# Graph-convolution kernel: half-quad aggregation windows of 24 nodes, and a rebalanced node prologue across the Scalar, Vector and Tensor engines

A Trainium2 kernel in raw Bass, reviewed for correctness before it was run.

## The reference

~~~python
import numpy as np
import jax
import jax.numpy as jnp
def _softmax(x, axis=-1):
    return jax.nn.softmax(x, axis=axis)
def _gelu(x):
    return jax.nn.gelu(x, approximate=True)
def _silu(x):
    return jax.nn.silu(x)
def _sigmoid(x):
    return jax.nn.sigmoid(x)
def _layernorm(x, axis=-1, eps=1e-05):
    m = jnp.mean(x, axis=axis, keepdims=True)
    v = jnp.var(x, axis=axis, keepdims=True)
    return (x - m) / jnp.sqrt(v + eps)
def _scatter_add(tgt, idx, src, axis=0):
    return tgt.at[idx].add(src)
def _segment_sum(src, seg, n):
    return jax.ops.segment_sum(src, seg, n)
kernel_name = 'mk_gnn_preln_d1_gnn_r32_c66ab1'
def setup_inputs(seed: int=0):
    np.random.seed(seed)
    _w = jnp.asarray
    def _rec_inputs():
        import jax
        import jax.numpy as jnp
        _gk = jax.random.key(seed)
        x = -0.000202 + 1 * jax.random.normal(jax.random.fold_in(_gk, 1), (3125, 128), jnp.float32)
        _s = jax.random.randint(jax.random.fold_in(_gk, 2), (25000,), 0, 3125, jnp.int32)
        _d = jax.random.randint(jax.random.fold_in(_gk, 3), (25000,), 0, 3125, jnp.int32)
        _loop = jnp.arange(3125, dtype=jnp.int32)
        src = jnp.concatenate([_s, _d, _loop])
        dst = jnp.concatenate([_d, _s, _loop])
        _o = jnp.argsort(dst, stable=True)
        src = src[_o]
        dst = dst[_o]
        edge_attr_10 = jax.random.uniform(jax.random.fold_in(_gk, 12), (53125, 10), jnp.float32, 0.0, 1)
        edge_attr_4 = 0.00109026 + 0.999989 * jax.random.normal(jax.random.fold_in(_gk, 13), (53125, 4), jnp.float32)
        node_vec1 = jax.random.uniform(jax.random.fold_in(_gk, 14), (3125, 1), jnp.float32, 0.0, 1)
        return (x, src, dst, edge_attr_10, edge_attr_4, node_vec1)
    x, src, dst, edge_attr_10, edge_attr_4, node_vec1 = _rec_inputs()
    def _L0_gnn_setup():
        import math
        import jax
        import jax.numpy as jnp
        import numpy as np
        MUL = 32
        N_NODES = 50000
        N_EDGES = 25000
        N_BASIS = 10
        N_HID = 100
        NUM_NEIGHBORS = 16.0
        def _fctp(x0, x1, attr, W0, W1):
            inv = 1.0 / math.sqrt(W0.shape[0])
            o0 = attr * (x0 @ W0) * inv
            o1 = attr[:, :, None] * jnp.einsum('nud,uw->nwd', x1, W1) * inv
            return (o0, o1)
        def _forward(node_input, node_attr, edge_attr, edge_length_embedded, W_sc0, W_sc1, W_l10, W_l11, W_l20, W_l21, W_fc1, W_fc2, edge_src, edge_dst):
            N = node_input.shape[0]
            x0 = node_input[:, :MUL]
            x1 = node_input[:, MUL:].reshape(N, MUL, 3)
            s0, s1 = _fctp(x0, x1, node_attr, W_sc0, W_sc1)
            y0, y1 = _fctp(x0, x1, node_attr, W_l10, W_l11)
            h = jax.nn.silu(edge_length_embedded @ W_fc1 * (1.0 / math.sqrt(N_BASIS)))
            w = h @ W_fc2 * (1.0 / math.sqrt(N_HID))
            w1, w2, w3, w4 = (w[:, 0 * MUL:1 * MUL], w[:, 1 * MUL:2 * MUL], w[:, 2 * MUL:3 * MUL], w[:, 3 * MUL:4 * MUL])
            x0s = y0[edge_src]
            x1s = y1[edge_src]
            ea0 = edge_attr[:, :1]
            ea1 = edge_attr[:, 1:]
            mid0a = w1 * x0s * ea0
            mid0b = w4 * jnp.einsum('eum,em->eu', x1s, ea1) * (1.0 / math.sqrt(3.0))
            mid1a = (w2 * x0s)[:, :, None] * ea1[:, None, :]
            mid1b = w3[:, :, None] * x1s * ea0[:, None, :]
            E = edge_attr.shape[0]
            edge_features = jnp.concatenate([mid0a, mid0b, mid1a.reshape(E, -1), mid1b.reshape(E, -1)], axis=1)
            agg = jax.ops.segment_sum(edge_features, edge_dst, num_segments=N)
            agg = agg * (1.0 / math.sqrt(NUM_NEIGHBORS))
            m0 = agg[:, :2 * MUL]
            m1 = agg[:, 2 * MUL:].reshape(N, 2 * MUL, 3)
            z0, z1 = _fctp(m0, m1, node_attr, W_l20, W_l21)
            c_s = math.sin(math.pi / 8.0)
            c_x = math.cos(math.pi / 8.0)
            out0 = c_s * s0 + c_x * z0
            out1 = c_s * s1 + c_x * z1
            return jnp.concatenate([out0, out1.reshape(N, -1)], axis=1)
        key = jax.random.key(seed)
        ks = jax.random.split(key, 14)
        return {'node_input': jax.random.normal(ks[0], (N_NODES, 4 * MUL), jnp.float32), 'node_attr': jnp.ones((N_NODES, 1), jnp.float32), 'edge_src': jax.random.randint(ks[1], (N_EDGES,), 0, N_NODES, dtype=jnp.int32), 'edge_dst': jax.random.randint(ks[2], (N_EDGES,), 0, N_NODES, dtype=jnp.int32), 'edge_attr': jax.random.normal(ks[3], (N_EDGES, 4), jnp.float32), 'edge_length_embedded': jax.random.uniform(ks[4], (N_EDGES, N_BASIS), dtype=jnp.float32), 'W_sc0': jax.random.normal(ks[5], (MUL, MUL), jnp.float32), 'W_sc1': jax.random.normal(ks[6], (MUL, MUL), jnp.float32), 'W_l10': jax.random.normal(ks[7], (MUL, MUL), jnp.float32), 'W_l11': jax.random.normal(ks[8], (MUL, MUL), jnp.float32), 'W_l20': jax.random.normal(ks[9], (2 * MUL, MUL), jnp.float32), 'W_l21': jax.random.normal(ks[10], (2 * MUL, MUL), jnp.float32), 'W_fc1': jax.random.normal(ks[11], (N_BASIS, N_HID), jnp.float32), 'W_fc2': jax.random.normal(ks[12], (N_HID, 4 * MUL), jnp.float32)}
    _L0_gnn_all = _L0_gnn_setup()
    _L0_gnn_in = {k: v for k, v in _L0_gnn_all.items() if k in ('W_sc0', 'W_sc1', 'W_l10', 'W_l11', 'W_l20', 'W_l21', 'W_fc1', 'W_fc2')}
    del _L0_gnn_all
    return {'x': x, 'src': src, 'dst': dst, 'edge_attr_10': edge_attr_10, 'edge_attr_4': edge_attr_4, 'node_vec1': node_vec1, 'L0_gnn_W_sc0': _L0_gnn_in['W_sc0'], 'L0_gnn_W_sc1': _L0_gnn_in['W_sc1'], 'L0_gnn_W_l10': _L0_gnn_in['W_l10'], 'L0_gnn_W_l11': _L0_gnn_in['W_l11'], 'L0_gnn_W_l20': _L0_gnn_in['W_l20'], 'L0_gnn_W_l21': _L0_gnn_in['W_l21'], 'L0_gnn_W_fc1': _L0_gnn_in['W_fc1'], 'L0_gnn_W_fc2': _L0_gnn_in['W_fc2']}
def reference(x, src, dst, edge_attr_10, edge_attr_4, node_vec1, L0_gnn_W_sc0, L0_gnn_W_sc1, L0_gnn_W_l10, L0_gnn_W_l11, L0_gnn_W_l20, L0_gnn_W_l21, L0_gnn_W_fc1, L0_gnn_W_fc2):
    import jax
    import jax.numpy as jnp
    def _L0_gnn_ref(node_input, node_attr, edge_src, edge_dst, edge_attr, edge_length_embedded, W_sc0, W_sc1, W_l10, W_l11, W_l20, W_l21, W_fc1, W_fc2):
        import math
        import jax
        import jax.numpy as jnp
        import numpy as np
        MUL = 32
        N_NODES = 50000
        N_EDGES = 25000
        N_BASIS = 10
        N_HID = 100
        NUM_NEIGHBORS = 16.0
        def _fctp(x0, x1, attr, W0, W1):
            inv = 1.0 / math.sqrt(W0.shape[0])
            o0 = attr * (x0 @ W0) * inv
            o1 = attr[:, :, None] * jnp.einsum('nud,uw->nwd', x1, W1) * inv
            return (o0, o1)
        def _forward(node_input, node_attr, edge_attr, edge_length_embedded, W_sc0, W_sc1, W_l10, W_l11, W_l20, W_l21, W_fc1, W_fc2, edge_src, edge_dst):
            N = node_input.shape[0]
            x0 = node_input[:, :MUL]
            x1 = node_input[:, MUL:].reshape(N, MUL, 3)
            s0, s1 = _fctp(x0, x1, node_attr, W_sc0, W_sc1)
            y0, y1 = _fctp(x0, x1, node_attr, W_l10, W_l11)
            h = jax.nn.silu(edge_length_embedded @ W_fc1 * (1.0 / math.sqrt(N_BASIS)))
            w = h @ W_fc2 * (1.0 / math.sqrt(N_HID))
            w1, w2, w3, w4 = (w[:, 0 * MUL:1 * MUL], w[:, 1 * MUL:2 * MUL], w[:, 2 * MUL:3 * MUL], w[:, 3 * MUL:4 * MUL])
            x0s = y0[edge_src]
            x1s = y1[edge_src]
            ea0 = edge_attr[:, :1]
            ea1 = edge_attr[:, 1:]
            mid0a = w1 * x0s * ea0
            mid0b = w4 * jnp.einsum('eum,em->eu', x1s, ea1) * (1.0 / math.sqrt(3.0))
            mid1a = (w2 * x0s)[:, :, None] * ea1[:, None, :]
            mid1b = w3[:, :, None] * x1s * ea0[:, None, :]
            E = edge_attr.shape[0]
            edge_features = jnp.concatenate([mid0a, mid0b, mid1a.reshape(E, -1), mid1b.reshape(E, -1)], axis=1)
            agg = jax.ops.segment_sum(edge_features, edge_dst, num_segments=N)
            agg = agg * (1.0 / math.sqrt(NUM_NEIGHBORS))
            m0 = agg[:, :2 * MUL]
            m1 = agg[:, 2 * MUL:].reshape(N, 2 * MUL, 3)
            z0, z1 = _fctp(m0, m1, node_attr, W_l20, W_l21)
            c_s = math.sin(math.pi / 8.0)
            c_x = math.cos(math.pi / 8.0)
            out0 = c_s * s0 + c_x * z0
            out1 = c_s * s1 + c_x * z1
            return jnp.concatenate([out0, out1.reshape(N, -1)], axis=1)
        return _forward(node_input, node_attr, edge_attr, edge_length_embedded, W_sc0, W_sc1, W_l10, W_l11, W_l20, W_l21, W_fc1, W_fc2, edge_src, edge_dst)
    h = jnp.maximum(_layernorm(x, axis=-1), 0.0)
    x = x + _L0_gnn_ref(h, node_vec1, src, dst, edge_attr_4, edge_attr_10, L0_gnn_W_sc0, L0_gnn_W_sc1, L0_gnn_W_l10, L0_gnn_W_l11, L0_gnn_W_l20, L0_gnn_W_l21, L0_gnn_W_fc1, L0_gnn_W_fc2)
    return x
_drawn_inputs = setup_inputs
def setup_inputs(seed=0):
    import zlib
    import numpy as np
    out = dict(_drawn_inputs(seed))
    spreads = {}
    factors = {}
    for name, (base, spread) in spreads.items():
        noise = np.random.default_rng([zlib.crc32(name.encode()), seed]).standard_normal(out[name].shape)
        drawn = base * np.exp(spread * noise) if base else spread * noise
        out[name] = jnp.asarray(drawn.astype(out[name].dtype))
    for name, factor in factors.items():
        out[name] = (out[name] * factor).astype(out[name].dtype)
    return out
~~~

## The kernel before

This version passed the check below.

~~~python
import math
from contextlib import ExitStack
import concourse.bass as bass
from concourse import mybir
P = 128
NODES, FEAT, MUL = 3125, 128, 32
EDGES, BASIS, HID = 53125, 10, 100
CHUNKS = -(-NODES // P)
NP = CHUNKS * P
TQ = 4
QE = TQ * P
QUADS = -(-EDGES // QE)
BODY = 8
SLOTS = 4
TURNS = QUADS // BODY
TILES = QUADS * TQ
WIN = 48
NK = 4
AHEAD = 2
LN_EPS = 1e-5
ROUND_UP = 0.51
assert QUADS % BODY == 0 and BODY % SLOTS == 0 and SLOTS % 2 == 0
C_SELF = math.sin(math.pi / 8) / math.sqrt(MUL)
C_AGG = (math.cos(math.pi / 8) / math.sqrt(2 * MUL) / math.sqrt(16.0)
         / math.sqrt(HID) / math.sqrt(MUL))
C_DOT = C_AGG / math.sqrt(3.0)
C_FC1 = 1.0 / math.sqrt(BASIS)
BATCHES = [(0, 4), (4, 8), (12, 8), (20, 5)]
GROUPS = [(c, min(4, CHUNKS - c)) for c in range(0, CHUNKS, 4)]
W_IN, W_SELF, W_AGG, W_DOT = 0, 128, 256, 384
W_COLS = W_DOT + 3 * 64
C_IDENT, C_IOTA = 0, 128
C_COLS = C_IOTA + WIN
def edge_conv_program(nc, x, attr, node_w, consts, fc1_w, fc2_w, src_idx, dst_tiles, dst_quads,
                      edge_at, lengths, y_table, out):
    f32, i32 = mybir.dt.float32, mybir.dt.int32
    ALU = mybir.AluOpType
    ACT = mybir.ActivationFunctionType
    AX = mybir.AxisListType
    ctx = ExitStack()
    with ctx:
        def sb(name, shape, dt=f32):
            return ctx.enter_context(nc.sbuf_tensor(name, shape, dt))
        def pb(name):
            return ctx.enter_context(nc.psum_tensor(name, [P, 512], f32))
        def sem(name):
            return ctx.enter_context(nc.semaphore(name))
        x_sb = sb("x_sb", [P, CHUNKS, FEAT])
        attr_sb = sb("attr_sb", [P, CHUNKS])
        stats = sb("stats", [P, CHUNKS, 6])
        m_sum = sb("m_sum", [P, CHUNKS])
        m_diff = sb("m_diff", [P, CHUNKS])
        v_sum = sb("v_sum", [P, CHUNKS])
        m_sq = sb("m_sq", [P, CHUNKS])
        mean = sb("mean", [P, CHUNKS])
        var = sb("var", [P, CHUNKS])
        std = sb("std", [P, CHUNKS])
        rstd = sb("rstd", [P, CHUNKS])
        xn = sb("xn", [P, CHUNKS, FEAT])
        h_t = sb("h_t", [P, CHUNKS, P])
        y_sb = xn
        w_sb = sb("w_sb", [P, W_COLS])
        c_sb = sb("c_sb", [P, C_COLS])
        ones = sb("ones", [P, P])
        fc1_sb = sb("fc1_sb", [BODY * BASIS, BODY, HID])
        fc2_sb = sb("fc2_sb", [HID, P])
        len_sb = sb("len_sb", [BODY * BASIS, (TURNS + 1) * QE])
        idx_sb = sb("idx_sb", [P, TILES + AHEAD * TQ], i32)
        idx_now = sb("idx_now", [P, SLOTS, TQ], i32)
        dst_sb = sb("dst_sb", [P, TILES + TQ], i32)
        dst_rel = sb("dst_rel", [P, TILES + TQ])
        ea_sb = sb("ea_sb", [P, TILES + TQ, NK])
        dq_sb = sb("dq_sb", [QUADS, QE], i32)
        q_min = sb("q_min", [QUADS, 1])
        q_max = sb("q_max", [QUADS, 1])
        q_span = sb("q_span", [QUADS, 1])
        diag = sb("diag", [QUADS, 2, QUADS])
        base_row = sb("base_row", [1, QUADS], i32)
        span_top = sb("span_top", [P, 1])
        rounds_sb = sb("rounds_sb", [P, 1], i32)
        h_sb = sb("h_sb", [HID, 2, QE])
        y_src = sb("y_src", [P, SLOTS, TQ, FEAT])
        prod = sb("prod", [P, 2, TQ, 2, FEAT])
        sel = sb("sel", [P, 2, TQ, NK, WIN])
        agg = sb("agg", [P, NK, NP])
        fc1_ps = [pb(f"fc1_ps{i}") for i in range(2)]
        w_ps = [pb(f"w_ps{i}") for i in range(2)]
        agg_ps = pb("agg_ps")
        self_ps = pb("self_ps")
        win_ps = pb("win_ps")
        s_x = [sem(f"s_x{i}") for i in range(len(BATCHES))]
        s_attr = sem("s_attr")
        s_nw = sem("s_nw")
        s_const = sem("s_const")
        s_fc = sem("s_fc")
        s_idx = sem("s_idx")
        s_dst = sem("s_dst")
        s_dq = sem("s_dq")
        s_ea = sem("s_ea")
        s_len = sem("s_len")
        s_ones = sem("s_ones")
        s_zero = sem("s_zero")
        s_chain = sem("s_chain")
        s_diag = sem("s_diag")
        s_win = sem("s_win")
        s_rounds = sem("s_rounds")
        s_var = sem("s_var")
        s_std = sem("s_std")
        s_xn = sem("s_xn")
        s_xt = sem("s_xt")
        s_ht = sem("s_ht")
        s_y = sem("s_y")
        s_ysb = sem("s_ysb")
        s_table = sem("s_table")
        s_self = sem("s_self")
        s_skip = sem("s_skip")
        s_wscaled = sem("s_wscaled")
        idx_staged = sem("idx_staged")
        y_free = sem("y_free")
        quads_begun = sem("quads_begun")
        gathered = [sem(f"gathered{j}") for j in range(SLOTS)]
        fc1_done = sem("fc1_done")
        silu_done = sem("silu_done")
        fc2_done = sem("fc2_done")
        sel_done = sem("sel_done")
        prod_a_done = sem("prod_a_done")
        prod_b_done = sem("prod_b_done")
        agg_done = sem("agg_done")
        summed = sem("summed")
        moved = sem("moved")
        s_o = sem("s_o")
        s_osb = sem("s_osb")
        s_out = sem("s_out")
        ident = c_sb[:, C_IDENT:C_IDENT + P]
        iota = c_sb[:, C_IOTA:C_IOTA + WIN]
        x_rows = x.rearrange("(c p) f -> p c f", p=P)
        y_rows = y_table.rearrange("(c p) f -> p c f", p=P)
        out_rows = out.rearrange("(c p) f -> p c f", p=P)
        block = ctx.enter_context(nc.Block())
        @block.sync
        def _(sp):
            for i, (c, n) in enumerate(BATCHES):
                sp.dma_start(x_sb[:, c:c + n, :], x_rows[:, c:c + n, :]).then_inc(s_x[i], 16)
                if i == 0:
                    sp.dma_start(c_sb[:, :], consts).then_inc(s_const, 16)
                    sp.dma_start(w_sb[:, :], node_w).then_inc(s_nw, 16)
                    sp.dma_start(attr_sb[:, :], attr).then_inc(s_attr, 16)
            sp.dma_start(fc1_sb[:, :, :], fc1_w).then_inc(s_fc, 16)
            sp.dma_start(fc2_sb[:, :], fc2_w).then_inc(s_fc, 16)
            sp.dma_start(idx_sb[:, :], src_idx).then_inc(s_idx, 16)
            sp.dma_start(ea_sb[:, :, :], edge_at).then_inc(s_ea, 16)
            sp.dma_start(len_sb[:, :], lengths).then_inc(s_len, 16)
            for g, (c, n) in enumerate(GROUPS):
                sp.wait_ge(s_ysb, g + 1)
                sp.dma_start(y_rows[:, c:c + n, :], y_sb[:, c:c + n, :]).then_inc(s_table, 16)
            for g, (c, n) in enumerate(GROUPS):
                sp.wait_ge(s_osb, g + 1)
                sp.dma_start(out_rows[:, c:c + n, :], x_sb[:, c:c + n, :]).then_inc(s_out, 16)
            sp.wait_ge(s_out, 16 * len(GROUPS))
        @block.gpsimd
        def _(pool):
            nc.gpsimd.memset(ones[:, :], 1.0).then_inc(s_ones, 1)
            nc.gpsimd.memset(agg[:, :, :], 0.0).then_inc(s_zero, 1)
            pool.wait_ge(s_rounds, 1)
            rounds = nc.gpsimd.value_load(rounds_sb[0:1, 0:1], min_val=1, max_val=NP)
            pool.wait_ge(s_table, 16 * len(GROUPS))
            with nc.gpsimd.Fori(0, rounds) as r:
                with nc.gpsimd.Fori(0, TURNS) as b:
                    for j in range(BODY):
                        step = r * QUADS + b * BODY + j
                        pool.wait_ge(idx_staged, step + 1)
                        pool.wait_ge(y_free, step + 1)
                        pool.sem_inc(quads_begun, 1)
                        for t in range(TQ):
                            pool.indirect_dma_start(
                                y_src[:, j % SLOTS, t, :], None, y_table[:, :],
                                bass.IndirectOffsetOnAxis(idx_now[:, j % SLOTS, t:t + 1], 0),
                            ).then_inc(gathered[j % SLOTS], 16)
        @block.scalar
        def _(act):
            act.dma_start(dq_sb[:, :], dst_quads).then_inc(s_dq, 16)
            act.dma_start(dst_sb[:, :], dst_tiles).then_inc(s_dst, 16)
            for i, (c, n) in enumerate(BATCHES):
                act.wait_ge(s_var, i + 1)
                nc.scalar.activation(std[:, c:c + n], var[:, c:c + n], ACT.Sqrt).then_inc(s_std, 1)
            act.wait_ge(s_attr, 16)
            ng = len(GROUPS)
            for g in range(ng + 1):
                if g < ng:
                    c, n = GROUPS[g]
                    act.wait_ge(s_xt, g + 1)
                    nc.scalar.activation(h_t[:, c:c + n, :], fc1_ps[g % 2][:, 0:n * P],
                                         ACT.Relu).then_inc(s_ht, 1)
                if g:
                    c, n = GROUPS[g - 1]
                    act.wait_ge(s_y, g)
                    for k in range(n):
                        last = nc.scalar.mul(y_sb[:, c + k, :], w_ps[(g - 1) % 2][:, k * P:(k + 1) * P],
                                             attr_sb[:, c + k:c + k + 1])
                    last.then_inc(s_ysb, 1)
            def stage(q_col, slot):
                nc.scalar.copy(idx_now[:, slot, :], idx_sb[:, q_col]).then_inc(idx_staged, 1)
            def silu(i):
                nc.scalar.activation(h_sb[:, i, :], fc1_ps[i][0:HID, :], ACT.Silu,
                                     scale=C_FC1).then_inc(silu_done, 1)
            act.wait_ge(s_idx, 16)
            for q in range(AHEAD):
                stage(slice(q * TQ, (q + 1) * TQ), q)
            act.wait_ge(fc1_done, 1)
            silu(0)
            act.wait_ge(s_rounds, 1)
            rounds = nc.scalar.value_load(rounds_sb[0:1, 0:1], min_val=1, max_val=NP)
            with nc.scalar.Fori(0, rounds) as r:
                with nc.scalar.Fori(0, TURNS) as b:
                    for j in range(BODY):
                        step = r * QUADS + b * BODY + j
                        act.wait_ge(y_free, step + AHEAD + 1)
                        stage(bass.ds((b * BODY + j + AHEAD) * TQ, TQ), (j + AHEAD) % SLOTS)
                        act.wait_ge(fc1_done, step + 2)
                        silu((j + 1) % 2)
        @block.vector
        def _(dve):
            links = [0]
            def link(ins):
                links[0] += 1
                ins.then_inc(s_chain, 1)
                dve.wait_ge(s_chain, links[0])
            dve.wait_ge(s_dq, 16)
            nc.vector.tensor_reduce(q_min[:, :], dq_sb[:, :], AX.X, ALU.min).then_inc(s_chain, 1)
            nc.vector.tensor_reduce(q_max[:, :], dq_sb[:, :], AX.X, ALU.max).then_inc(s_chain, 1)
            links[0] += 2
            dve.wait_ge(s_chain, links[0])
            link(nc.vector.tensor_tensor(q_span[:, :], q_max[:, :], q_min[:, :], ALU.subtract))
            dve.wait_ge(s_const, 16)
            nc.vector.tensor_scalar(diag[:, 0, :], ident[0:QUADS, 0:QUADS], q_min[:, 0:1], None, ALU.mult)
            nc.vector.tensor_scalar(diag[:, 1, :], ident[0:QUADS, 0:QUADS], q_span[:, 0:1], None,
                                    ALU.mult).then_inc(s_diag, 1)
            def normalise(i):
                c, n = BATCHES[i]
                cs = slice(c, c + n)
                dve.wait_ge(s_x[i], 16)
                for k in range(c, c + n):
                    last = nc.vector.bn_stats(stats[:, k, :], x_sb[:, k, :])
                link(last)
                m0, v0, m1, v1 = (stats[:, cs, k] for k in (1, 2, 4, 5))
                nc.vector.tensor_tensor(m_diff[:, cs], m0, m1, ALU.subtract)
                nc.vector.tensor_tensor(m_sum[:, cs], m0, m1, ALU.add)
                link(nc.vector.tensor_tensor(v_sum[:, cs], v0, v1, ALU.add))
                nc.vector.tensor_scalar(mean[:, cs], m_sum[:, cs], 0.5, None, ALU.mult)
                nc.vector.tensor_scalar(v_sum[:, cs], v_sum[:, cs], 1.0 / FEAT, LN_EPS, ALU.mult, ALU.add)
                link(nc.vector.scalar_tensor_tensor(m_sq[:, cs], m_diff[:, cs], 0.25, m_diff[:, cs],
                                                    ALU.mult, ALU.mult))
                nc.vector.tensor_tensor(var[:, cs], m_sq[:, cs], v_sum[:, cs], ALU.add).then_inc(s_var, 1)
                dve.wait_ge(s_std, i + 1)
                link(nc.vector.reciprocal(rstd[:, cs], std[:, cs]))
                for k in range(c, c + n):
                    nc.vector.tensor_scalar(xn[:, k, :], x_sb[:, k, :], mean[:, k:k + 1], rstd[:, k:k + 1],
                                            ALU.subtract, ALU.mult).then_inc(s_xn, 1)
            normalise(0)
            normalise(1)
            dve.wait_ge(s_win, 1)
            nc.vector.tensor_copy(base_row[:, :], win_ps[0:1, 0:QUADS])
            link(nc.vector.tensor_reduce(span_top[:, :], win_ps[:, QUADS:2 * QUADS], AX.X, ALU.max))
            nc.vector.tensor_scalar(rounds_sb[:, :], span_top[:, :], 1.0 / WIN, ROUND_UP,
                                    ALU.mult, ALU.add).then_inc(s_rounds, 1)
            normalise(2)
            normalise(3)
            dve.wait_ge(s_dst, 16)
            nc.vector.tensor_tensor(
                dst_rel[:, 0:TILES].rearrange("p (q t) -> p q t", t=TQ),
                dst_sb[:, 0:TILES].rearrange("p (q t) -> p q t", t=TQ),
                win_ps[:, 0:QUADS].unsqueeze(2).to_broadcast([P, QUADS, TQ]), ALU.subtract)
            link(nc.vector.tensor_tensor(dst_rel[:, TILES:], dst_sb[:, TILES:],
                                         win_ps[:, 0:1].to_broadcast([P, TQ]), ALU.subtract))
            link(nc.vector.tensor_scalar(dst_rel[:, TILES:], dst_rel[:, TILES:], float(WIN), None,
                                         ALU.subtract))
            dve.wait_ge(s_nw, 16)
            nc.vector.tensor_scalar(w_sb[:, W_SELF:W_AGG], w_sb[:, W_SELF:W_AGG], C_SELF, None,
                                    ALU.mult).then_inc(s_wscaled, 1)
            nc.vector.tensor_scalar(w_sb[:, W_AGG:W_DOT], w_sb[:, W_AGG:W_DOT], C_AGG, None, ALU.mult)
            for lo, hi, scale in ((0, 32, C_AGG), (32, 64, C_DOT), (64, 128, C_DOT)):
                last = nc.vector.tensor_scalar(w_sb[lo:hi, W_DOT:], w_sb[lo:hi, W_DOT:], scale, None,
                                               ALU.mult)
            last.then_inc(s_wscaled, 1)
            def build_sel(col, i):
                for t in range(TQ):
                    last = nc.vector.scalar_tensor_tensor(
                        sel[:, i, t, :, :],
                        iota.unsqueeze(1).to_broadcast([P, NK, WIN]),
                        dst_rel[:, bass.ds(col + t, 1)],
                        ea_sb[:, bass.ds(col + t, 1), :].rearrange("p o k -> p (o k)").unsqueeze(2)
                        .to_broadcast([P, NK, WIN]),
                        ALU.is_equal, ALU.mult)
                last.then_inc(sel_done, 1)
            dve.wait_ge(s_ea, 16)
            build_sel(0, 0)
            for g, (c, n) in enumerate(GROUPS):
                dve.wait_ge(s_self, g + 1)
                ps = (agg_ps, self_ps)[g % 2]
                for k in range(n):
                    last = nc.vector.scalar_tensor_tensor(
                        x_sb[:, c + k, :], ps[:, k * P:(k + 1) * P], attr_sb[:, c + k:c + k + 1],
                        x_sb[:, c + k, :], ALU.mult, ALU.add)
                last.then_inc(s_skip, 1)
            dve.sem_inc(y_free, SLOTS)
            dve.sem_inc(summed, 1)
            dve.wait_ge(s_zero, 1)
            rounds = nc.vector.value_load(rounds_sb[0:1, 0:1], min_val=1, max_val=NP)
            with nc.vector.Fori(0, rounds) as r:
                with nc.vector.Fori(0, TURNS) as b:
                    for j in range(BODY):
                        i = j % 2
                        quad = b * BODY + j
                        step = r * QUADS + quad
                        base = nc.vector.value_load(base_row[0:1, bass.ds(quad, 1)],
                                                    min_val=0, max_val=NP - WIN)
                        dve.wait_ge(fc2_done, step + 1)
                        use = (r * TURNS + b) * (BODY // SLOTS) + j // SLOTS + 1
                        dve.wait_ge(gathered[j % SLOTS], use * (16 * TQ))
                        w = w_ps[i][:, :].rearrange("p (t k u) -> p t k u", t=TQ, k=4)
                        y = y_src[:, j % SLOTS, :, :].rearrange("p t (k u) -> p t k u", k=4)
                        pr = prod[:, i, :, :, :].rearrange("p t a (k u) -> p t a k u", k=4)
                        nc.vector.tensor_tensor(
                            pr[:, :, :, 0, :], w[:, :, 0:2, :],
                            y[:, :, 0:1, :].to_broadcast([P, TQ, 2, MUL]), ALU.mult)
                        nc.vector.tensor_tensor(
                            pr[:, :, 0, 1:4, :], w[:, :, 2:3, :].to_broadcast([P, TQ, 3, MUL]),
                            y[:, :, 1:4, :], ALU.mult).then_inc(prod_a_done, 1)
                        last = nc.vector.tensor_tensor(
                            pr[:, :, 1, 1:4, :], w[:, :, 3:4, :].to_broadcast([P, TQ, 3, MUL]),
                            y[:, :, 1:4, :], ALU.mult)
                        last.then_inc(prod_b_done, 1)
                        build_sel((quad + 1) * TQ, (j + 1) % 2)
                        dve.wait_ge(prod_b_done, step + 1)
                        dve.sem_inc(y_free, 1)
                        dve.wait_ge(agg_done, step + 1)
                        dve.wait_ge(summed, step + 1)
                        here = agg[:, :, bass.ds(base, WIN)]
                        nc.vector.tensor_tensor(
                            here, here, agg_ps[:, 0:NK * WIN].rearrange("p (k n) -> p k n", k=NK),
                            ALU.add).then_inc(summed, 1)
                dve.wait_ge(sel_done, (r + 1) * QUADS + 1)
                nc.vector.tensor_scalar(dst_rel[:, :], dst_rel[:, :], float(WIN), None,
                                        ALU.subtract).then_inc(moved, 1)
                nc.vector.tensor_scalar(base_row[:, :], base_row[:, :], float(WIN), float(NP - WIN),
                                        ALU.add, ALU.min).then_inc(moved, 1)
                dve.wait_ge(moved, (r + 1) * 2)
            for g, (c, n) in enumerate(GROUPS):
                dve.wait_ge(s_o, g + 1)
                for k in range(n):
                    last = nc.vector.scalar_tensor_tensor(
                        x_sb[:, c + k, :], w_ps[g % 2][:, k * P:(k + 1) * P],
                        attr_sb[:, c + k:c + k + 1], x_sb[:, c + k, :], ALU.mult, ALU.add)
                last.then_inc(s_osb, 1)
        @block.tensor
        def _(pe):
            pe.wait_ge(s_ones, 1)
            pe.wait_ge(s_diag, 1)
            nc.tensor.matmul(win_ps[:, 0:2 * QUADS], ones[0:QUADS, :],
                             diag[:, :, :].rearrange("q a n -> q (a n)"),
                             start=True, stop=True).then_inc(s_win, 1)
            pe.wait_ge(s_const, 16)
            pe.wait_ge(s_nw, 16)
            ng = len(GROUPS)
            for g in range(ng + 1):
                if g < ng:
                    c, n = GROUPS[g]
                    if g >= 2:
                        pe.wait_ge(s_ht, g - 1)
                    for k in range(n):
                        pe.wait_ge(s_xn, c + k + 1)
                        last = nc.tensor.transpose(fc1_ps[g % 2][:, k * P:(k + 1) * P], xn[:, c + k, :],
                                                   ident)
                    last.then_inc(s_xt, 1)
                if g:
                    c, n = GROUPS[g - 1]
                    pe.wait_ge(s_ht, g)
                    if g >= 3:
                        pe.wait_ge(s_ysb, g - 2)
                    for k in range(n):
                        last = nc.tensor.matmul(w_ps[(g - 1) % 2][:, k * P:(k + 1) * P], h_t[:, c + k, :],
                                                w_sb[:, W_IN:W_IN + P], start=True, stop=True)
                    last.then_inc(s_y, 1)
            def fc1(col, group, i):
                nc.tensor.matmul(fc1_ps[i][0:HID, :], fc1_sb[:, group, :], len_sb[:, col],
                                 start=True, stop=True).then_inc(fc1_done, 1)
            def fc2(i):
                for t in range(TQ):
                    last = nc.tensor.matmul(w_ps[i][:, t * P:(t + 1) * P], h_sb[:, i, t * P:(t + 1) * P],
                                            fc2_sb[:, :], start=True, stop=True)
                last.then_inc(fc2_done, 1)
            pe.wait_ge(s_fc, 32)
            pe.wait_ge(s_len, 16)
            pe.wait_ge(s_ht, ng)
            fc1(slice(0, QE), 0, 0)
            fc1(slice(0, QE), 1, 1)
            pe.wait_ge(s_ysb, ng)
            pe.wait_ge(silu_done, 1)
            fc2(0)
            pe.wait_ge(s_wscaled, 1)
            for g, (c, n) in enumerate(GROUPS):
                if g >= 2:
                    pe.wait_ge(s_skip, g - 1)
                ps = (agg_ps, self_ps)[g % 2]
                for k in range(n):
                    last = nc.tensor.matmul(ps[:, k * P:(k + 1) * P], h_t[:, c + k, :],
                                            w_sb[:, W_SELF:W_SELF + P], start=True, stop=True)
                last.then_inc(s_self, 1)
            pe.wait_ge(s_skip, ng)
            pe.wait_ge(s_rounds, 1)
            rounds = nc.tensor.value_load(rounds_sb[0:1, 0:1], min_val=1, max_val=NP)
            with nc.tensor.Fori(0, rounds) as r:
                with nc.tensor.Fori(0, TURNS) as b:
                    for j in range(BODY):
                        i = j % 2
                        step = r * QUADS + b * BODY + j
                        pe.wait_ge(silu_done, step + 2)
                        fc2((j + 1) % 2)
                        fc1(bass.ds((b + (j + 2) // BODY) * QE, QE), (j + 2) % BODY, i)
                        pe.wait_ge(sel_done, step + 1)
                        pe.wait_ge(prod_a_done, step + 1)
                        for t in range(TQ):
                            nc.tensor.matmul(agg_ps[:, 0:WIN], prod[:, i, t, 0, :], sel[:, i, t, 0, :],
                                             start=(t == 0), stop=(t == TQ - 1))
                        pe.wait_ge(prod_b_done, step + 1)
                        for t in range(TQ):
                            last = nc.tensor.matmul(agg_ps[:, WIN:NK * WIN], prod[:, i, t, 1, :],
                                                    sel[:, i, t, 1:NK, :].rearrange("p k n -> p (k n)"),
                                                    start=(t == 0), stop=(t == TQ - 1))
                        last.then_inc(agg_done, 1)
            pe.wait_ge(s_wscaled, 2)
            pe.wait_ge(summed, rounds * QUADS + 1)
            for g, (c, n) in enumerate(GROUPS):
                if g >= 2:
                    pe.wait_ge(s_osb, g - 1)
                for k in range(n):
                    o = w_ps[g % 2][:, k * P:(k + 1) * P]
                    nodes = slice((c + k) * P, (c + k + 1) * P)
                    nc.tensor.matmul(o, agg[:, 0, nodes], w_sb[:, W_AGG:W_AGG + P], start=True, stop=False)
                    for d in range(3):
                        cols = o.rearrange("p (k u) -> p k u", k=4)[:, 0:d + 2:d + 1, :]
                        wd = w_sb[:, W_DOT + 64 * d:W_DOT + 64 * (d + 1)].rearrange("p (k u) -> p k u", k=2)
                        last = nc.tensor.matmul(cols, agg[:, 1 + d, nodes], wd, start=False, stop=(d == 2))
                last.then_inc(s_o, 1)
def kernel(x, src, dst, edge_attr_10, edge_attr_4, node_vec1, L0_gnn_W_sc0, L0_gnn_W_sc1,
           L0_gnn_W_l10, L0_gnn_W_l11, L0_gnn_W_l20, L0_gnn_W_l21, L0_gnn_W_fc1, L0_gnn_W_fc2):
    import numpy as np
    import concourse.bacc as bacc
    from concourse.bass_utils import run_bass_kernel_spmd
    f = np.float32
    def by_direction(a):
        v = a[:, MUL:].reshape(-1, MUL, 3).transpose(0, 2, 1).reshape(-1, 3 * MUL)
        return np.concatenate([a[:, :MUL], v], axis=1)
    def padded(a, rows):
        o = np.zeros((rows,) + a.shape[1:], a.dtype)
        o[:a.shape[0]] = a
        return o
    def blocks(w0, w1):
        o = np.zeros((FEAT, FEAT), f)
        for k, w in enumerate((w0, w1, w1, w1)):
            o[k * MUL:(k + 1) * MUL, k * MUL:(k + 1) * MUL] = w
        return o
    x, src, dst = np.asarray(x), np.asarray(src), np.asarray(dst)
    ea, lens = np.asarray(edge_attr_4), np.asarray(edge_attr_10)
    w20, w21 = np.asarray(L0_gnn_W_l20), np.asarray(L0_gnn_W_l21)
    E = QUADS * QE
    node_w = np.zeros((FEAT, W_COLS), f)
    node_w[:, W_IN:W_IN + P] = blocks(L0_gnn_W_l10, L0_gnn_W_l11)
    node_w[:, W_SELF:W_SELF + P] = blocks(L0_gnn_W_sc0, L0_gnn_W_sc1)
    node_w[:, W_AGG:W_AGG + P] = blocks(w20[:MUL], w21[MUL:])
    for d in range(3):
        c = W_DOT + 64 * d
        node_w[MUL * (d + 1):MUL * (d + 2), c:c + MUL] = w20[MUL:]
        node_w[:MUL, c + MUL:c + 2 * MUL] = w21[:MUL]
    consts = np.zeros((P, C_COLS), f)
    consts[:, C_IDENT:C_IDENT + P] = np.eye(P, dtype=f)
    consts[:, C_IOTA:C_IOTA + WIN] = np.arange(WIN, dtype=f)
    fc1_w = np.zeros((BODY, BASIS, BODY, HID), f)
    for j in range(BODY):
        fc1_w[j, :, j] = L0_gnn_W_fc1
    def tiles(a, extra):
        t = a.reshape((TILES, P) + a.shape[1:])
        t = t.transpose((1, 0) + tuple(range(2, t.ndim)))
        return np.concatenate([t, t[:, :extra]], axis=1)
    src_p = padded(src, E)
    dst_p = np.concatenate([dst, np.repeat(dst[-1:], E - EDGES)])
    len_p = padded(lens, E).reshape(TURNS, BODY, QE, BASIS).transpose(1, 3, 0, 2).reshape(
        BODY * BASIS, TURNS * QE)
    arrays = {
        "x": by_direction(padded(x, NP)),
        "attr": padded(np.asarray(node_vec1), NP).reshape(CHUNKS, P).T,
        "node_w": node_w,
        "consts": consts,
        "fc1_w": fc1_w.reshape(BODY * BASIS, BODY, HID),
        "fc2_w": np.asarray(L0_gnn_W_fc2),
        "src_idx": tiles(src_p, AHEAD * TQ),
        "dst_tiles": tiles(dst_p, TQ),
        "dst_quads": dst_p.reshape(QUADS, QE),
        "edge_at": tiles(padded(ea, E), TQ),
        "lengths": np.concatenate([len_p, len_p[:, :QE]], axis=1),
    }
    arrays = {f"{k}_dram": np.ascontiguousarray(a) for k, a in arrays.items()}
    nc = bacc.Bacc("TRN2", target_bir_lowering=False, num_devices=1)
    args = [nc.dram_tensor(k, a.shape, mybir.dt.from_np(a.dtype), kind="ExternalInput").ap()
            for k, a in arrays.items()]
    y_table = nc.dram_tensor("y_table", (NP, FEAT), mybir.dt.float32, kind="Internal").ap()
    out = nc.dram_tensor("out_dram", (NP, FEAT), mybir.dt.float32, kind="ExternalOutput").ap()
    edge_conv_program(nc, *args, y_table, out)
    o = run_bass_kernel_spmd(nc, [arrays], core_ids=[0]).results[0]["out_dram"][:NODES]
    v = o[:, MUL:].reshape(NODES, 3, MUL).transpose(0, 2, 1).reshape(NODES, 3 * MUL)
    return np.concatenate([o[:, :MUL], v], axis=1)
~~~

## The change

The change splits each 512-edge quad into two 256-edge halves, each with its own base row. The one-hot selection window then shrinks from 48 to 24 nodes, which halves the selection build and the width of the aggregation matmuls. It also reshapes the prologue: the Scalar engine applies the layer norm as one scale-and-bias activation per chunk, and the Vector engine multiplies the node table by the node attribute straight out of PSUM. Loads are reordered and spread over two queues so that the statistics start first and the window search follows.

~~~diff
--- before.py
+++ after.py
@@ -13,21 +13,24 @@
 BODY = 8
 SLOTS = 4
 TURNS = QUADS // BODY
 TILES = QUADS * TQ
-WIN = 48
+HQ = 2
+WIN = 24
 NK = 4
 AHEAD = 2
 LN_EPS = 1e-5
 ROUND_UP = 0.51
+PAIRS = QUADS * HQ
 assert QUADS % BODY == 0 and BODY % SLOTS == 0 and SLOTS % 2 == 0
 C_SELF = math.sin(math.pi / 8) / math.sqrt(MUL)
 C_AGG = (math.cos(math.pi / 8) / math.sqrt(2 * MUL) / math.sqrt(16.0)
          / math.sqrt(HID) / math.sqrt(MUL))
 C_DOT = C_AGG / math.sqrt(3.0)
 C_FC1 = 1.0 / math.sqrt(BASIS)
 BATCHES = [(0, 4), (4, 8), (12, 8), (20, 5)]
 GROUPS = [(c, min(4, CHUNKS - c)) for c in range(0, CHUNKS, 4)]
+BATCH_OF = [next(i for i, (b, m) in enumerate(BATCHES) if b <= c < b + m) for c, _ in GROUPS]
 W_IN, W_SELF, W_AGG, W_DOT = 0, 128, 256, 384
 W_COLS = W_DOT + 3 * 64
 C_IDENT, C_IOTA = 0, 128
 C_COLS = C_IOTA + WIN
@@ -51,9 +54,9 @@
         m_sum = sb("m_sum", [P, CHUNKS])
         m_diff = sb("m_diff", [P, CHUNKS])
         v_sum = sb("v_sum", [P, CHUNKS])
         m_sq = sb("m_sq", [P, CHUNKS])
-        mean = sb("mean", [P, CHUNKS])
+        shift = sb("shift", [P, CHUNKS])
         var = sb("var", [P, CHUNKS])
         std = sb("std", [P, CHUNKS])
         rstd = sb("rstd", [P, CHUNKS])
         xn = sb("xn", [P, CHUNKS, FEAT])
@@ -69,14 +72,14 @@
         idx_now = sb("idx_now", [P, SLOTS, TQ], i32)
         dst_sb = sb("dst_sb", [P, TILES + TQ], i32)
         dst_rel = sb("dst_rel", [P, TILES + TQ])
         ea_sb = sb("ea_sb", [P, TILES + TQ, NK])
-        dq_sb = sb("dq_sb", [QUADS, QE], i32)
-        q_min = sb("q_min", [QUADS, 1])
-        q_max = sb("q_max", [QUADS, 1])
-        q_span = sb("q_span", [QUADS, 1])
-        diag = sb("diag", [QUADS, 2, QUADS])
-        base_row = sb("base_row", [1, QUADS], i32)
+        dq_sb = sb("dq_sb", [QUADS, HQ, QE // HQ], i32)
+        p_min = sb("p_min", [QUADS, HQ])
+        p_max = sb("p_max", [QUADS, HQ])
+        p_span = sb("p_span", [QUADS, HQ])
+        diag = sb("diag", [QUADS, 2, HQ, QUADS])
+        base_row = sb("base_row", [1, PAIRS], i32)
         span_top = sb("span_top", [P, 1])
         rounds_sb = sb("rounds_sb", [P, 1], i32)
         h_sb = sb("h_sb", [HID, 2, QE])
         y_src = sb("y_src", [P, SLOTS, TQ, FEAT])
@@ -105,8 +108,9 @@
         s_win = sem("s_win")
         s_rounds = sem("s_rounds")
         s_var = sem("s_var")
         s_std = sem("s_std")
+        s_rstd = sem("s_rstd")
         s_xn = sem("s_xn")
         s_xt = sem("s_xt")
         s_ht = sem("s_ht")
         s_y = sem("s_y")
@@ -138,17 +142,18 @@
         out_rows = out.rearrange("(c p) f -> p c f", p=P)
         block = ctx.enter_context(nc.Block())
         @block.sync
         def _(sp):
-            for i, (c, n) in enumerate(BATCHES):
+            def load_x(i):
+                c, n = BATCHES[i]
                 sp.dma_start(x_sb[:, c:c + n, :], x_rows[:, c:c + n, :]).then_inc(s_x[i], 16)
-                if i == 0:
-                    sp.dma_start(c_sb[:, :], consts).then_inc(s_const, 16)
-                    sp.dma_start(w_sb[:, :], node_w).then_inc(s_nw, 16)
-                    sp.dma_start(attr_sb[:, :], attr).then_inc(s_attr, 16)
+            load_x(0)
+            load_x(1)
+            sp.dma_start(c_sb[:, :], consts).then_inc(s_const, 16)
+            load_x(2)
+            load_x(3)
+            sp.dma_start(dq_sb[:, :, :], dst_quads).then_inc(s_dq, 16)
             sp.dma_start(fc1_sb[:, :, :], fc1_w).then_inc(s_fc, 16)
-            sp.dma_start(fc2_sb[:, :], fc2_w).then_inc(s_fc, 16)
-            sp.dma_start(idx_sb[:, :], src_idx).then_inc(s_idx, 16)
             sp.dma_start(ea_sb[:, :, :], edge_at).then_inc(s_ea, 16)
             sp.dma_start(len_sb[:, :], lengths).then_inc(s_len, 16)
             for g, (c, n) in enumerate(GROUPS):
                 sp.wait_ge(s_ysb, g + 1)
@@ -177,28 +182,35 @@
                                 bass.IndirectOffsetOnAxis(idx_now[:, j % SLOTS, t:t + 1], 0),
                             ).then_inc(gathered[j % SLOTS], 16)
         @block.scalar
         def _(act):
-            act.dma_start(dq_sb[:, :], dst_quads).then_inc(s_dq, 16)
+            act.dma_start(w_sb[:, :], node_w).then_inc(s_nw, 16)
+            act.dma_start(attr_sb[:, :], attr).then_inc(s_attr, 16)
+            act.dma_start(fc2_sb[:, :], fc2_w).then_inc(s_fc, 16)
+            act.dma_start(idx_sb[:, :], src_idx).then_inc(s_idx, 16)
             act.dma_start(dst_sb[:, :], dst_tiles).then_inc(s_dst, 16)
-            for i, (c, n) in enumerate(BATCHES):
+            def deviations(i):
+                c, n = BATCHES[i]
                 act.wait_ge(s_var, i + 1)
                 nc.scalar.activation(std[:, c:c + n], var[:, c:c + n], ACT.Sqrt).then_inc(s_std, 1)
-            act.wait_ge(s_attr, 16)
-            ng = len(GROUPS)
-            for g in range(ng + 1):
-                if g < ng:
-                    c, n = GROUPS[g]
-                    act.wait_ge(s_xt, g + 1)
-                    nc.scalar.activation(h_t[:, c:c + n, :], fc1_ps[g % 2][:, 0:n * P],
-                                         ACT.Relu).then_inc(s_ht, 1)
-                if g:
-                    c, n = GROUPS[g - 1]
-                    act.wait_ge(s_y, g)
-                    for k in range(n):
-                        last = nc.scalar.mul(y_sb[:, c + k, :], w_ps[(g - 1) % 2][:, k * P:(k + 1) * P],
-                                             attr_sb[:, c + k:c + k + 1])
-                    last.then_inc(s_ysb, 1)
+            def normalise(g):
+                c, n = GROUPS[g]
+                act.wait_ge(s_rstd, BATCH_OF[g] + 1)
+                for k in range(c, c + n):
+                    nc.scalar.activation(xn[:, k, :], x_sb[:, k, :], ACT.Identity, bias=shift[:, k:k + 1],
+                                         scale=rstd[:, k:k + 1]).then_inc(s_xn, 1)
+            def relu(g):
+                c, n = GROUPS[g]
+                act.wait_ge(s_xt, g + 1)
+                nc.scalar.activation(h_t[:, c:c + n, :], fc1_ps[g % 2][:, 0:n * P],
+                                     ACT.Relu).then_inc(s_ht, 1)
+            for g in range(len(GROUPS) + 2):
+                if g < len(GROUPS):
+                    if g == 0 or BATCH_OF[g] != BATCH_OF[g - 1]:
+                        deviations(BATCH_OF[g])
+                    normalise(g)
+                if g >= 2:
+                    relu(g - 2)
             def stage(q_col, slot):
                 nc.scalar.copy(idx_now[:, slot, :], idx_sb[:, q_col]).then_inc(idx_staged, 1)
             def silu(i):
                 nc.scalar.activation(h_sb[:, i, :], fc1_ps[i][0:HID, :], ACT.Silu,
@@ -224,55 +236,75 @@
             def link(ins):
                 links[0] += 1
                 ins.then_inc(s_chain, 1)
                 dve.wait_ge(s_chain, links[0])
-            dve.wait_ge(s_dq, 16)
-            nc.vector.tensor_reduce(q_min[:, :], dq_sb[:, :], AX.X, ALU.min).then_inc(s_chain, 1)
-            nc.vector.tensor_reduce(q_max[:, :], dq_sb[:, :], AX.X, ALU.max).then_inc(s_chain, 1)
-            links[0] += 2
-            dve.wait_ge(s_chain, links[0])
-            link(nc.vector.tensor_tensor(q_span[:, :], q_max[:, :], q_min[:, :], ALU.subtract))
-            dve.wait_ge(s_const, 16)
-            nc.vector.tensor_scalar(diag[:, 0, :], ident[0:QUADS, 0:QUADS], q_min[:, 0:1], None, ALU.mult)
-            nc.vector.tensor_scalar(diag[:, 1, :], ident[0:QUADS, 0:QUADS], q_span[:, 0:1], None,
-                                    ALU.mult).then_inc(s_diag, 1)
-            def normalise(i):
+            def statistics(i):
                 c, n = BATCHES[i]
                 cs = slice(c, c + n)
                 dve.wait_ge(s_x[i], 16)
                 for k in range(c, c + n):
                     last = nc.vector.bn_stats(stats[:, k, :], x_sb[:, k, :])
                 link(last)
                 m0, v0, m1, v1 = (stats[:, cs, k] for k in (1, 2, 4, 5))
+                nc.vector.tensor_tensor(m_sum[:, cs], m0, m1, ALU.add)
                 nc.vector.tensor_tensor(m_diff[:, cs], m0, m1, ALU.subtract)
-                nc.vector.tensor_tensor(m_sum[:, cs], m0, m1, ALU.add)
                 link(nc.vector.tensor_tensor(v_sum[:, cs], v0, v1, ALU.add))
-                nc.vector.tensor_scalar(mean[:, cs], m_sum[:, cs], 0.5, None, ALU.mult)
                 nc.vector.tensor_scalar(v_sum[:, cs], v_sum[:, cs], 1.0 / FEAT, LN_EPS, ALU.mult, ALU.add)
                 link(nc.vector.scalar_tensor_tensor(m_sq[:, cs], m_diff[:, cs], 0.25, m_diff[:, cs],
                                                     ALU.mult, ALU.mult))
                 nc.vector.tensor_tensor(var[:, cs], m_sq[:, cs], v_sum[:, cs], ALU.add).then_inc(s_var, 1)
+            def scales(i):
+                c, n = BATCHES[i]
+                cs = slice(c, c + n)
                 dve.wait_ge(s_std, i + 1)
                 link(nc.vector.reciprocal(rstd[:, cs], std[:, cs]))
-                for k in range(c, c + n):
-                    nc.vector.tensor_scalar(xn[:, k, :], x_sb[:, k, :], mean[:, k:k + 1], rstd[:, k:k + 1],
-                                            ALU.subtract, ALU.mult).then_inc(s_xn, 1)
-            normalise(0)
-            normalise(1)
+                nc.vector.scalar_tensor_tensor(shift[:, cs], m_sum[:, cs], -0.5, rstd[:, cs],
+                                               ALU.mult, ALU.mult).then_inc(s_rstd, 1)
+            def table(g):
+                c, n = GROUPS[g]
+                dve.wait_ge(s_y, g + 1)
+                nc.vector.tensor_tensor(
+                    y_sb[:, c:c + n, :], w_ps[g % 2][:, 0:n * P].rearrange("p (c f) -> p c f", f=FEAT),
+                    attr_sb[:, c:c + n].unsqueeze(2).to_broadcast([P, n, FEAT]), ALU.mult).then_inc(s_ysb, 1)
+            dve.sem_inc(y_free, SLOTS)
+            dve.sem_inc(summed, 1)
+            statistics(0)
+            scales(0)
+            statistics(1)
+            scales(1)
+            statistics(2)
+            scales(2)
+            statistics(3)
+            scales(3)
+            dve.wait_ge(s_dq, 16)
+            nc.vector.tensor_reduce(p_min[:, :], dq_sb[:, :, :], AX.X, ALU.min)
+            link(nc.vector.tensor_reduce(p_max[:, :], dq_sb[:, :, :], AX.X, ALU.max))
+            link(nc.vector.tensor_tensor(p_span[:, :], p_max[:, :], p_min[:, :], ALU.subtract))
+            dve.wait_ge(s_const, 16)
+            for a, ends in enumerate((p_min, p_span)):
+                for h in range(HQ):
+                    last = nc.vector.tensor_scalar(diag[:, a, h, :], ident[0:QUADS, 0:QUADS],
+                                                   ends[:, h:h + 1], None, ALU.mult)
+            last.then_inc(s_diag, 1)
+            dve.wait_ge(s_attr, 16)
+            for g in range(len(GROUPS)):
+                table(g)
             dve.wait_ge(s_win, 1)
-            nc.vector.tensor_copy(base_row[:, :], win_ps[0:1, 0:QUADS])
-            link(nc.vector.tensor_reduce(span_top[:, :], win_ps[:, QUADS:2 * QUADS], AX.X, ALU.max))
+            starts = win_ps[:, 0:PAIRS].rearrange("p (h q) -> p q h", h=HQ)
+            nc.vector.tensor_copy(base_row[:, :].rearrange("p (q h) -> p q h", h=HQ), starts[0:1, :, :])
+            link(nc.vector.tensor_reduce(span_top[:, :], win_ps[:, PAIRS:2 * PAIRS], AX.X, ALU.max))
             nc.vector.tensor_scalar(rounds_sb[:, :], span_top[:, :], 1.0 / WIN, ROUND_UP,
                                     ALU.mult, ALU.add).then_inc(s_rounds, 1)
-            normalise(2)
-            normalise(3)
             dve.wait_ge(s_dst, 16)
+            th = TQ // HQ
             nc.vector.tensor_tensor(
-                dst_rel[:, 0:TILES].rearrange("p (q t) -> p q t", t=TQ),
-                dst_sb[:, 0:TILES].rearrange("p (q t) -> p q t", t=TQ),
-                win_ps[:, 0:QUADS].unsqueeze(2).to_broadcast([P, QUADS, TQ]), ALU.subtract)
-            link(nc.vector.tensor_tensor(dst_rel[:, TILES:], dst_sb[:, TILES:],
-                                         win_ps[:, 0:1].to_broadcast([P, TQ]), ALU.subtract))
+                dst_rel[:, 0:TILES].rearrange("p (q h t) -> p q h t", h=HQ, t=th),
+                dst_sb[:, 0:TILES].rearrange("p (q h t) -> p q h t", h=HQ, t=th),
+                starts.unsqueeze(3).to_broadcast([P, QUADS, HQ, th]), ALU.subtract)
+            link(nc.vector.tensor_tensor(
+                dst_rel[:, TILES:].rearrange("p (h t) -> p h t", h=HQ),
+                dst_sb[:, TILES:].rearrange("p (h t) -> p h t", h=HQ),
+                starts[:, 0, :].unsqueeze(2).to_broadcast([P, HQ, th]), ALU.subtract))
             link(nc.vector.tensor_scalar(dst_rel[:, TILES:], dst_rel[:, TILES:], float(WIN), None,
                                          ALU.subtract))
             dve.wait_ge(s_nw, 16)
             nc.vector.tensor_scalar(w_sb[:, W_SELF:W_AGG], w_sb[:, W_SELF:W_AGG], C_SELF, None,
@@ -301,20 +333,18 @@
                     last = nc.vector.scalar_tensor_tensor(
                         x_sb[:, c + k, :], ps[:, k * P:(k + 1) * P], attr_sb[:, c + k:c + k + 1],
                         x_sb[:, c + k, :], ALU.mult, ALU.add)
                 last.then_inc(s_skip, 1)
-            dve.sem_inc(y_free, SLOTS)
-            dve.sem_inc(summed, 1)
             dve.wait_ge(s_zero, 1)
             rounds = nc.vector.value_load(rounds_sb[0:1, 0:1], min_val=1, max_val=NP)
             with nc.vector.Fori(0, rounds) as r:
                 with nc.vector.Fori(0, TURNS) as b:
                     for j in range(BODY):
                         i = j % 2
                         quad = b * BODY + j
                         step = r * QUADS + quad
-                        base = nc.vector.value_load(base_row[0:1, bass.ds(quad, 1)],
-                                                    min_val=0, max_val=NP - WIN)
+                        bases = [nc.vector.value_load(base_row[0:1, bass.ds(quad * HQ + h, 1)],
+                                                      min_val=0, max_val=NP - WIN) for h in range(HQ)]
                         dve.wait_ge(fc2_done, step + 1)
                         use = (r * TURNS + b) * (BODY // SLOTS) + j // SLOTS + 1
                         dve.wait_ge(gathered[j % SLOTS], use * (16 * TQ))
                         w = w_ps[i][:, :].rearrange("p (t k u) -> p t k u", t=TQ, k=4)
@@ -333,13 +363,14 @@
                         build_sel((quad + 1) * TQ, (j + 1) % 2)
                         dve.wait_ge(prod_b_done, step + 1)
                         dve.sem_inc(y_free, 1)
                         dve.wait_ge(agg_done, step + 1)
-                        dve.wait_ge(summed, step + 1)
-                        here = agg[:, :, bass.ds(base, WIN)]
-                        nc.vector.tensor_tensor(
-                            here, here, agg_ps[:, 0:NK * WIN].rearrange("p (k n) -> p k n", k=NK),
-                            ALU.add).then_inc(summed, 1)
+                        for h in range(HQ):
+                            dve.wait_ge(summed, step * HQ + h + 1)
+                            here = agg[:, :, bass.ds(bases[h], WIN)]
+                            nc.vector.tensor_tensor(
+                                here, here, agg_ps[:, h * NK * WIN:(h + 1) * NK * WIN]
+                                .rearrange("p (k n) -> p k n", k=NK), ALU.add).then_inc(summed, 1)
                 dve.wait_ge(sel_done, (r + 1) * QUADS + 1)
                 nc.vector.tensor_scalar(dst_rel[:, :], dst_rel[:, :], float(WIN), None,
                                         ALU.subtract).then_inc(moved, 1)
                 nc.vector.tensor_scalar(base_row[:, :], base_row[:, :], float(WIN), float(NP - WIN),
@@ -353,13 +384,8 @@
                         attr_sb[:, c + k:c + k + 1], x_sb[:, c + k, :], ALU.mult, ALU.add)
                 last.then_inc(s_osb, 1)
         @block.tensor
         def _(pe):
-            pe.wait_ge(s_ones, 1)
-            pe.wait_ge(s_diag, 1)
-            nc.tensor.matmul(win_ps[:, 0:2 * QUADS], ones[0:QUADS, :],
-                             diag[:, :, :].rearrange("q a n -> q (a n)"),
-                             start=True, stop=True).then_inc(s_win, 1)
             pe.wait_ge(s_const, 16)
             pe.wait_ge(s_nw, 16)
             ng = len(GROUPS)
             for g in range(ng + 1):
@@ -380,8 +406,13 @@
                     for k in range(n):
                         last = nc.tensor.matmul(w_ps[(g - 1) % 2][:, k * P:(k + 1) * P], h_t[:, c + k, :],
                                                 w_sb[:, W_IN:W_IN + P], start=True, stop=True)
                     last.then_inc(s_y, 1)
+            pe.wait_ge(s_ones, 1)
+            pe.wait_ge(s_diag, 1)
+            nc.tensor.matmul(win_ps[:, 0:2 * PAIRS], ones[0:QUADS, :],
+                             diag[:, :, :, :].rearrange("q a h n -> q (a h n)"),
+                             start=True, stop=True).then_inc(s_win, 1)
             def fc1(col, group, i):
                 nc.tensor.matmul(fc1_ps[i][0:HID, :], fc1_sb[:, group, :], len_sb[:, col],
                                  start=True, stop=True).then_inc(fc1_done, 1)
             def fc2(i):
@@ -418,19 +449,26 @@
                         fc2((j + 1) % 2)
                         fc1(bass.ds((b + (j + 2) // BODY) * QE, QE), (j + 2) % BODY, i)
                         pe.wait_ge(sel_done, step + 1)
                         pe.wait_ge(prod_a_done, step + 1)
-                        for t in range(TQ):
-                            nc.tensor.matmul(agg_ps[:, 0:WIN], prod[:, i, t, 0, :], sel[:, i, t, 0, :],
-                                             start=(t == 0), stop=(t == TQ - 1))
+                        th = TQ // HQ
+                        for h in range(HQ):
+                            at = h * NK * WIN
+                            for t in range(th):
+                                nc.tensor.matmul(agg_ps[:, at:at + WIN], prod[:, i, h * th + t, 0, :],
+                                                 sel[:, i, h * th + t, 0, :],
+                                                 start=(t == 0), stop=(t == th - 1))
                         pe.wait_ge(prod_b_done, step + 1)
-                        for t in range(TQ):
-                            last = nc.tensor.matmul(agg_ps[:, WIN:NK * WIN], prod[:, i, t, 1, :],
-                                                    sel[:, i, t, 1:NK, :].rearrange("p k n -> p (k n)"),
-                                                    start=(t == 0), stop=(t == TQ - 1))
+                        for h in range(HQ):
+                            at = h * NK * WIN
+                            for t in range(th):
+                                last = nc.tensor.matmul(
+                                    agg_ps[:, at + WIN:at + NK * WIN], prod[:, i, h * th + t, 1, :],
+                                    sel[:, i, h * th + t, 1:NK, :].rearrange("p k n -> p (k n)"),
+                                    start=(t == 0), stop=(t == th - 1))
                         last.then_inc(agg_done, 1)
             pe.wait_ge(s_wscaled, 2)
-            pe.wait_ge(summed, rounds * QUADS + 1)
+            pe.wait_ge(summed, rounds * PAIRS + 1)
             for g, (c, n) in enumerate(GROUPS):
                 if g >= 2:
                     pe.wait_ge(s_osb, g - 1)
                 for k in range(n):
@@ -494,9 +532,9 @@
         "fc1_w": fc1_w.reshape(BODY * BASIS, BODY, HID),
         "fc2_w": np.asarray(L0_gnn_W_fc2),
         "src_idx": tiles(src_p, AHEAD * TQ),
         "dst_tiles": tiles(dst_p, TQ),
-        "dst_quads": dst_p.reshape(QUADS, QE),
+        "dst_quads": dst_p.reshape(QUADS, HQ, QE // HQ),
         "edge_at": tiles(padded(ea, E), TQ),
         "lengths": np.concatenate([len_p, len_p[:, :QE]], axis=1),
     }
     arrays = {f"{k}_dram": np.ascontiguousarray(a) for k, a in arrays.items()}
~~~

## The check

The check is the build for the chip, then a run in the instruction-level simulator with its race detector on. The run must end, and the outputs must be finite and agree with the reference within bounds. The ways it can end:

A. it passes
B. a data race: two accesses to the same memory (SBUF, PSUM or DRAM) that nothing orders, a PSUM bank conflict among them
C. a semaphore race: a wait that different increments can meet, or an increment or clear that is not ordered with a wait and can change what the wait sees
D. deadlock or hang: instructions wait on each other for ever, whether the build finds the cycle, the simulator stops, or the run times out
E. NaN or inf turns up in an output or on the way
F. wrong values: finite, but they differ from the reference by more than the check allows
G. a read of memory that was never written or still holds another tile's data, or an access out of bounds
H. the build refuses the kernel: no space, an operand or instruction that the hardware rules do not allow, or a check of the builder such as low-precision accumulation
I. the chip stops the program with an error

## The review, before the run

Numbers used: 104 quads, 13 turns, `PAIRS` = 208, 25 chunks, 7 groups, `BATCH_OF` = 0,1,1,2,2,3,3.

**Prologue deadlock (least trusted).** The Vector engine reaches `table(0)` only after `scales(3)`, which needs `s_std` = 4.
- The Scalar engine issues `deviations(3)` at g=5, after `relu(2)`, which needs `s_xt` = 3.
- The Tensor engine gives `s_xt` = 3 at its g=2, needing only `s_xn` = 12 and `s_ht` = 1. Its first wait on the table, `pe.wait_ge(s_ysb, g - 2)`, comes at g=3, after group 3 is transposed.
- `relu(3)` needs only that transpose. `relu(4)` needs `table(0)`, which by then waits on no later Scalar work.
- The moved window matmul needs `s_diag`, signalled before the tables. `s_win` is awaited after them. No cycle.

**xn / y_sb alias.** `table(g)` overwrites xn after `s_y` = g+1. That matmul follows the group's transposes, and the transposes waited for `s_xn`. The Scalar write, Tensor read and Vector write are therefore ordered. `w_ps[g % 2]` is rewritten only after the matching `s_ysb`. `fc2(0)` waits for `s_ysb` = 7.

**x_sb, shift, rstd.** The Scalar engine reads them after `s_rstd`. The Vector engine increments it after waiting for `s_x[i]`, linking the reciprocal and writing shift. The later skip write to x_sb follows through `s_xn`, the Tensor engine and `s_self`. `attr_sb` is guarded by `dve.wait_ge(s_attr, 16)`. `s_fc` now has producers on two queues, but the wait for 32 needs both.

**Early credits.** `y_free` and `summed` are seeded earlier. Gathers still wait for `s_table` and `idx_staged`, and nothing else used y_src. Staging and silu may start sooner, but `fc1_done` and the slot credits still order h_sb and idx_now.

**summed.** It starts at 1. The waits are `step * HQ + h + 1`, with one increment per add. The h=1 add, whose window may overlap h=0's, therefore waits for it. The total is 1 + 208·rounds, which equals the final Tensor wait.

**agg_ps.** The halves take columns 0–95 and 96–191. The Trainium skill's PSUM page says a first matmul clears written bits for the whole bank within its quadrants. Here all four groups run one after another and each closes before the next starts, so no partial sum is lost. The next step's matmuls wait for `prod_a_done`, produced after both adds in Vector order.

**Window layout.** diag flattens to (a h q), and 416 fp32 columns fit one bank. `starts` views it as q,h. base_row is written as q·2+h and read at `quad * HQ + h`. dst_rel splits tiles as q,h,t, matching `reshape(QUADS, HQ, QE // HQ)` and `h * th + t`. The broadcast operand has three free dimensions, as the existing products do. Each subtraction reads only one PSUM tensor. The tail columns use quad 0's two starts minus 24.

**Rounds.** Span 23 gives 23/24 + 0.51 = 1.468, so 1. Span 24 gives 1.51, so 2. With mean in-degree 17, 256 edges cover about 15 nodes, so one round is expected. First-round bases stay at or below 3124, under `NP - WIN` = 3176.

**Numerics and initialisation.** The fused `x*rstd - mean*rstd` is accurate at this data scale. Padded rows have variance eps and give zero. Every aggregation column read has been written, and agg is zeroed before `s_zero`.

**Space.** sel shrinks by 3072 bytes per partition. diag and base_row grow by about 1.2 KiB together. One semaphore is added. There are now two base registers per step, live only within that step; register pressure on the Vector engine is a small build risk.

A 88%, B 3%, C 1%, D 2%, E 0.5%, F 2%, G 1%, H 2%, I 0.5%.
Forecast: A

## The result

The version passed the check.

## Which parts matter

Each of these was run through the same check:

- the change without its part at lines 384 to 498 (from `def fc1(col, group, i):`) of the kernel before: deadlocked ("DeadlockException: Deadlock detected! / simulate(): machine quiescent with 46 timeline(s) still parked — deadlock: /   core 0 I-1678: parked on DeviceAcquire { device: Engine { engine: PE, component: WAIT_STAGE }, role: OTHER, parts: DeviceParts { mask: 65535, mode: 0 } }")

## Why

The run passed, so the points below explain why the orderings hold. Only one of them was probed by leaving code out.

**The window matmul.** `s_win` has one increment in the program, on the matmul into `win_ps`. The change deletes that matmul at the top of the Tensor block and adds it again after the node loop, just before `def fc1(col, group, i):`. The version without the part from that line on has the deletion but not the new copy, so nothing raises `s_win`.

By the code, the stops then follow in this order:
- The Vector engine finishes the seven `table(g)` calls and stops at `dve.wait_ge(s_win, 1)`, which stands before the write of `rounds_sb` and before the weight scaling.
- The Tensor engine gets past `pe.wait_ge(s_ysb, ng)` and stops at `pe.wait_ge(s_wscaled, 1)`.
- The Scalar and GpSimd engines stop at `s_rounds`.

The run did deadlock. Its message shows an instruction parked on the Tensor engine's wait stage and names no semaphore, so this chain rests on the code. The part also holds the aggregation loop, the final `summed` wait and the host reshape, so the run says nothing about those separately.

**Why the matmul had to move, and where to.** `s_diag` now comes after `scales(3)`.
- Suppose the matmul had stayed first in the Tensor block. The Tensor engine would wait there for `s_diag`, before any transpose. The Scalar engine would stop at `relu(0)`, which needs `s_xt`. That stands before `deviations(2)`, so `scales(2)` would never finish, and it stands before `s_diag` in Vector order. That is a cycle (not run).
- Suppose instead the Vector engine had waited on `s_win` before the tables. The Tensor engine would stop in its trip g=3 at `pe.wait_ge(s_ysb, g - 2)`, with the matmul still ahead of it, while the Vector engine waited for that matmul before `table(0)`. That is also a cycle (not run).

As written, the last `relu` before `deviations(3)` in Scalar order is `relu(2)`. `relu(2)` needs the transposes of group 2, which need no table. The Vector engine therefore reaches `s_diag` and the tables.

**Two adds per step.** The halves' windows can overlap: 256 edges cover about 15 nodes and a window holds 24. `dve.wait_ge(summed, step * HQ + h + 1)` holds the second add until the first has landed. One wait before the pair would have left a read-modify-write of the same `agg` columns unordered (not run). The count ends at 1 + 208 per round, which is what `rounds * PAIRS + 1` asks for.

**One PSUM bank for four groups.** The halves use columns 0–95 and 96–191 of `agg_ps`. Each two-matmul group closes before the next `start`, so clearing the bank's written bits loses no open sum. Putting `t` outside `h` would have interleaved groups, and a later `start` would then have made an open group overwrite its partial sum (not run).

**Layout.** `diag` is flattened as (a h q), `starts` reads the sums in `win_ps` as q,h, and `base_row` is stored and loaded at `quad * HQ + h`. The tile split q,h,t agrees with `dst_p.reshape(QUADS, HQ, QE // HQ)`. The correct values confirm that these agree.

**Not settled.** The number of rounds is not shown. By average degree it is probably one, in which case the base advance, the clamp at `NP - WIN` and the `moved` path ran once and nothing read what they wrote. In that case the rounding of `ROUND_UP` at a span of exactly 24 is untested too.

## On a chip

The pass does not show speed, nor accuracy on silicon: the layer norm now runs as a Scalar activation, and the float-to-integer conversion behind `rounds_sb` is described by nothing shown. The order of the two `agg` adds on one engine rests on their `summed` wait on a chip too: the Trainium skill's page "VectorE: DVE Perf Modes" reports stale same-engine reads between consecutive instructions with no semaphore between them.

## The review in hindsight

The forecast of a pass was right. The deciding step was the prologue trace, above all "The moved window matmul needs `s_diag`, signalled before the tables. `s_win` is awaited after them." That fixes both sides of the one exchange whose loss, by the code, stopped the left-out run. Counting `summed` as 1 + 208·rounds and checking that the PSUM groups close in turn settled the other two large risks.

One small flaw stands in "Span 24 gives 1.51, so 2": this assumes a round-to-nearest conversion that no line or page shows. The formula was already in the earlier version, and one round is likely here, so the outcome probably did not depend on it.

The review could have gone one step further and noted that the matmul's old place would have closed a cycle with `relu(0)` and `scales(2)`. That would have shown the move to be necessary and not only harmless.

## What to carry to other kernels

When a change moves a producer between places in an engine's stream, count the increments left for its semaphore: the run that dropped the new copy of the window matmul deadlocked. Then walk each engine's waits in code order around the new place, and try the old place as well. When one accumulation becomes several in a PSUM bank, check that each group closes before the next one starts. Check that every read-modify-write on the Vector engine that may overlap the one before it waits for that one's completion.
